# A change to a kernel

A Trainium2 kernel in raw Bass. Each change is traced through the code before it is run; then its result is given, and at the end why.

## The inputs

From the reference program:

~~~python
kernel_name = 'mk_macaron_d1_jaxref_r8_ac6f80'
~~~

The reference program's inputs, by name, type and shape:

~~~text
L0_attn_qkv: float32 [4, 1024, 128]
L0_attn_Wq: float32 [128, 128]
L0_attn_bq: float32 [128]
L0_attn_Wk: float32 [128, 32]
L0_attn_bk: float32 [32]
L0_attn_Wv: float32 [128, 32]
L0_attn_bv: float32 [32]
L0_attn_Wo: float32 [128, 128]
L0_attn_bo: float32 [128]
L0_attn_slopes: float32 [16]
L0_ffn_gate_w: float32 [8, 128]
L0_ffn_lb_bias: float32 [8]
L0_ffn_expert_gate_w: float32 [8, 64, 128]
L0_ffn_expert_up_w: float32 [8, 64, 128]
L0_ffn_expert_down_w: float32 [8, 128, 64]
L0_ffn_shared_gate_w: float32 [128, 128]
L0_ffn_shared_up_w: float32 [128, 128]
L0_ffn_shared_down_w: float32 [128, 128]
~~~

## The kernel

This version passes the check below. Parts that the changes do not touch are left out, as marked.

~~~python
from collections import namedtuple
from contextlib import ExitStack
import concourse.bass as bass
from concourse import mybir
F32 = mybir.dt.float32
BF16 = mybir.dt.bfloat16
ALU = mybir.AluOpType
ACT = mybir.ActivationFunctionType
AX = mybir.AxisListType
P = 128
BATCH, SEQ, DM = 4, 1024, 128
TILES = BATCH * SEQ // P
GT = 4
GN = GT * P
GROUPS = TILES // GT
HEADS, KVH, DH = 16, 4, 8
HPG = HEADS // KVH
UNITS = BATCH * KVH
EXPERTS, INTER = 8, 64
HT = (EXPERTS * INTER + 2 * INTER) // P
# ... lines 21 to 25 left out
RUNS = [(0, 3), (1, 2), (2, 1)]
PARTS = sum(n for _, n in RUNS)
# ... lines 28 to 30 left out
RG = 64
SLOTS = 2
assert K2 <= RG and HPG == 2 * SLOTS
LOADS = 6
STORES = len(RUNS) + PARTS
HEAD_ORDER = (0, 2, 1, 3)
HALF = 512
QT = HALF // P
# ... lines 39 to 41 left out
def pass1_pieces():
# ... lines 43 to 46 left out
    out += [(QT, h, 1, 0, HALF, False) for h in HEAD_ORDER]
    out += [(QT + 1, h, 2, HALF, 2 * P, True) for h in pairs]
    out += [(QT + 1, h, 1, 0, HALF, False) for h in HEAD_ORDER]
    for t in (2, 3):
        out += [(QT + t, h, 1, HALF, P * (t + 1), True) for h in HEAD_ORDER]
        out += [(QT + t, h, 1, 0, HALF, False) for h in HEAD_ORDER]
    return out
PIECES = pass1_pieces()
NP1 = len(PIECES)
FIRST_HALF = sum(t < QT for t, *_ in PIECES)
SECOND_STACK = PIECES.index((0, 0, 4, 0, P, True))
PER_STEP = [(2, 1, 0, 0), (0, 1, 1, 0), (0, 2, 2, 1), (0, 2, 0, 0), (0, 3, 0, 0), (0, 2, 0, 1),
            (0, 3, 1, 1), (1, 0, 2, 1), (0, 2, 0, 1), (0, 2, 0, 0), (1, 0, 2, 0), (2, 1, 0, 0)]
assert sum(map(sum, PER_STEP)) == NP1 and len(PER_STEP) == NSTEP
def part(s, k):
    start = sum(map(sum, PER_STEP[:s])) + sum(PER_STEP[s][:k])
    return range(start, start + PER_STEP[s][k])
RING, SBANK, OBANK = 3, 3, 7
# ... lines 65 to 72 stand in the diff
OT1_STEP = 4
OT0_STEP = 6
W0_STEP = 5
FFN_SEMS = ("ve", "rs", "nm", "nm2", "xn", "T", "xA", "gl", "lg", "sig", "sel", "mT", "mk", "G", "U", "sg", "h", "tot", "tops",
            "wds", "Y", "yT", "T2", "x", "ch_up", "ch_down", "ve2", "rs2", "xn2", "Tb", "xTb", "Q", "K", "V", "qf",
            "kf", "pq", "pk", "v", "dw0", "dw1", "out")
FfnSems = namedtuple("FfnSems", FFN_SEMS)
def after(eng, sem, value):
    if value > 0:
        eng.wait_ge(sem, value)
class Chain:
    def __init__(self, eng, sem):
        self.eng, self.sem = eng, sem
        self.base, self.n = 0, 0
    def at(self, base):
        self.base, self.n = base, 0
    def link(self, ins):
        self.n += 1
        ins.then_inc(self.sem, 1)
        self.eng.wait_ge(self.sem, self.base + self.n)
class Ring:
    def __init__(self):
        self.emptied = []
    def take(self, sem, value):
        n = len(self.emptied)
        self.emptied.append((sem, value))
        return n % RING, n
def over_groups(body):
    for c in range(GROUPS):
        body(c, c % 2, c == 0, c == GROUPS - 1)
# ... lines 103 to 105 left out
def macaron(nc, dram, out):
    ctx = ExitStack()
    with ctx:
        def sb(name, shape, dt=F32):
            return ctx.enter_context(nc.sbuf_tensor(name, shape, dt))
        def sem(name):
            return ctx.enter_context(nc.semaphore(name))
        ps = ctx.enter_context(nc.psum_tensor("ps", [P, 8, 512], F32))
# ... lines 114 to 133 left out
        wds = sb("wds", [P, HT, P])
# ... lines 135 to 137 left out
        wkv = sb("wkv", [P, 2 * KVH * DH])
# ... lines 139 to 147 left out
        h_all = sb("h_all", [P, GROUPS, HT, GN])
# ... lines 149 to 154 left out
        xn = sb("xn", [P, GT, P])
        xnT = sb("xnT", [P, 2, GN])
# ... lines 157 to 164 left out
        yT = sb("yT", [P, 2, GN])
# ... lines 166 to 170 left out
        v_all = sb("v_all", [P, UNITS, SEQ // P, DH])
# ... lines 172 to 175 left out
        vb = sb("vb", [P, 2, SEQ // P, 32])
        mx = sb("mx", [P, 2, 2, QT, HPG])
        mm_ = sb("mm_", [P, QT, HPG])
        wb = sb("wb", [P, 2, 2, SLOTS, QT], BF16)
        wt = sb("wt", [2 * HPG * QT, 2, P], BF16)
        osb = sb("osb", [P, 2, HALF])
        krows = osb[0:RG + BIAS_ROWS].rearrange("p a n -> p (a n)")
# ... lines 183 to 190 stand in the diff
        top = [choice[:, 7 * SW + n * TILES:7 * SW + n * TILES + TILES] for n in range(7)]
        at_rows = attn[0:HEADS].rearrange("p u t e -> p (u t e)").bitcast(BF16)\
            .rearrange("p (r n) -> p r n", n=SEQ)
        bias_st = at_rows[:, 0:6, :]
        bias_f = h_all[0:HEADS, GROUPS - 1, 0:2, :].rearrange("p a n -> p (a n)")
        bias_r = h_all[0:HEADS, GROUPS - 1, 2:4, :].rearrange("p a n -> p (a n)")
        small_loads = [(ident, "ident"), (gate_w, "gate_w"), (lb, "lb"), (rank, "rank")]
        const_loads = [(c128[:, P:8 * P], "masks"), (esel_f, "esel"), (slope[:, 0:1], "slopes"), (qpos, "qpos")]
        ffn_loads = [(wg, "wg"), (wu, "wu")]
        late_loads = [(wd, "wd"), (krows[0:BIAS_ROWS], "krows"), (krows[RG:RG + BIAS_ROWS], "krows"), (bq, "bq"), (bk, "bk"), (bv, "bv"), (bo, "bo"), (wq, "wq"),
                      (wkv, "wkv"), (wo, "wo")]
# ... lines 202 to 212 left out
        s_ks0 = sem("s_ks0")
        def ffn_sems(n):
            return FfnSems(*[sem(f"f{n}_{name}") for name in FFN_SEMS])
        f1, f2 = ffn_sems(1), ffn_sems(2)
        a_ld = [[sem("a_ld_first_even"), sem("a_ld_first_odd")], [sem("a_ld_second_even"), sem("a_ld_second_odd")]]
        a_vb = sem("a_vb")
        a_in = sem("a_in")
        a_out = sem("a_out")
        a_w = sem("a_w")
        a_wc = sem("a_wc")
        a_wd = [sem("a_wd_first"), sem("a_wd_second")]
        a_sc = sem("a_sc")
        a_ex = sem("a_ex")
        a_pv = sem("a_pv")
        a_ov = sem("a_ov")
        a_on = sem("a_on")
        a_ch = sem("a_ch")
        o_an, o_T, o_aT, o_y, o_x, o_bo = (sem(f"o_{n}") for n in ("an", "T", "aT", "y", "x", "bo"))
        block = ctx.enter_context(nc.Block())
        def xt(c):
# ... lines 233 to 238 stand in the diff
            def load(names, s):
                for dst, name in names:
                    sp.dma_start(dst[tuple(slice(None) for _ in dst.shape)], dram[name]).then_inc(s, 16)
            sp.dma_start(xt(0), xd[0]).then_inc(s_x[0], 16)
            sp.dma_start(xt(1), xd[1]).then_inc(s_x[1], 16)
            load(ffn_loads, s_w)
            for c in range(2, GROUPS):
                sp.dma_start(xt(c), xd[c]).then_inc(s_x[c], 16)
            load(const_loads, s_const)
            load(late_loads, s_late)
            sp.wait_ge(s_bst, 1)
            sp.dma_start(bias_scr[:, 0:2, :], bias_st[:, 0, None, :].broadcast_to([HEADS, 2, SEQ])).then_inc(s_bdma, 16)
            sp.dma_start(bias_scr[:, 2:5, :], bias_st[:, 1:4, :]).then_inc(s_bdma, 16)
            for n in range(2):
                sp.dma_start(bias_scr[:, 5 + 2 * n:7 + 2 * n, :],
                             bias_st[:, 4 + n, None, :].broadcast_to([HEADS, 2, SEQ])).then_inc(s_bdma, 16)
            sp.wait_ge(s_bdma, 16 * 4)
            def store_parts(c, b, half):
                sp.wait_ge(f1.pq, c + 1)
                sp.wait_ge(f1.pk, c + 1)
                par = half
                n = slice(half * GN, half * GN + GN)
                dw = f1.dw1 if half else f1.dw0
                r = 0
                for part, products in RUNS:
                    sp.dma_start(q_scr[b, :, r:r + products, n],
                                 qp[:, par, part, None, :].broadcast_to([P, products, GN])).then_inc(dw, 16)
                    for m in range(products):
                        sp.dma_start(k_scr[b, :, r + m, n].rearrange("k (t n) -> t k n", t=GT), kp[:, par, m])\
                            .then_inc(dw, 16)
                    r += products
            def load_stack(i, par, g, half):
                s = a_ld[half][par]
                n = slice(half * HALF, half * HALF + HALF)
                for r in range(2):
                    at, h0 = RG * r, SLOTS * r
                    sp.dma_start(qs[at:at + BIAS_ROWS, par, half, :, :],
                                 bias_scr[HPG * g + h0:HPG * g + h0 + SLOTS, :, n].rearrange("h r n -> r h n"))\
                        .then_inc(s, 16)
                    sp.dma_start(ks[at + BIAS_ROWS:at + K1, par, n], k_units[i, :, n]).then_inc(s, 16)
                    sp.dma_start(qs[at + BIAS_ROWS:at + K1, par, half, :, :],
                                 q_units[i, h0:h0 + SLOTS, :, n].rearrange("h m n -> m h n")).then_inc(s, 16)
            def load_maxima(i, par, j):
                sp.wait_ge(a_wc, 2 * i + j + 1)
                for r in range(2):
                    w = HPG * QT
# ... lines 285 to 303 stand in the diff
                sp.wait_ge(a_ex, NEXP * (i - 2) + SLOTS * 2 * QT)
                load_stack(i, g % 2, g, 0)
                sp.wait_ge(a_ex, NEXP * (i - 1))
                load_stack(i, g % 2, g, 1)
            def unit_loads(i, par, first, last):
                load_maxima(i, par, 1)
                if not last:
# ... lines 311 to 317 stand in the diff
                sp.wait_ge(f2.x, c + 1)
                sp.dma_start(od[c], xt(c)).then_inc(f2.out, 16)
            sp.wait_ge(f2.out, 16 * GROUPS)
        @block.gpsimd
        def _(pool):
            pool.memset(mhalf[:, :], -0.5)
            pool.memset(ones[:, :], 1.0)
            pool.memset(mask_w[:, 0:HALF - P], 0.0)
# ... lines 326 to 329 left out
            pool.memset(vb[:, :, :, DH:DH + 1], 1.0).then_inc(s_init, 1)
# ... lines 331 to 334 left out
            def rsqrt(c, par, ve_sem, xn_sem, rs_sem):
                pool.wait_ge(ve_sem, c + 1)
                after(pool, xn_sem, c - 1)
# ... lines 338 to 341 left out
            pool.wait_ge(f1.U, HT * GROUPS)
            over_groups(lambda c, par, first, last: rsqrt(c, par, f1.ve2, f1.xn2, f1.rs2))
            pool.wait_ge(s_late, 16 * len(late_loads))
            pool.wait_ge(f1.rs2, GROUPS)
            pool.wait_ge(f1.xn2, GROUPS)
# ... lines 347 to 351 left out
            def load_v(i, par):
                after(pool, a_pv, NSTEP * (i - 1))
                pool.tensor_copy(vb[:, par, :, 0:DH], v_all[:, i, :, :]).then_inc(a_vb, 1)
# ... lines 355 to 359 left out
            pool.wait_ge(f1.v, GROUPS)
# ... lines 361 to 365 left out
        def _(act):
            copy = ACT.Copy
            for dst, name in small_loads:
                act.dma_start(dst[:, :], dram[name]).then_inc(s_small, 16)
            def constants():
                act.wait_ge(s_init, 2)
                act.wait_ge(s_const, 16 * len(const_loads))
                act.activation(cb[:, :, :], c128[:, 0:7 * P].rearrange("p (a n) -> p a n", n=P), copy).then_inc(s_cb, 1)
                act.activation(mask_w[:, HALF - P:HALF], c128[:, 7 * P:8 * P], copy)
                act.activation(esel[0:EXPERTS, :], esel_f[:, :], copy).then_inc(s_cb, 1)
            def stack_constants():
                act.wait_ge(s_late, 16 * len(late_loads))
                act.activation(bqs[:, :], bq[:, :], copy, scale=QSCALE).then_inc(s_cb, 1)
                act.wait_ge(s_kz, 1)
                for r in range(2):
                    rows = slice(RG * r, RG * r + BIAS_ROWS)
                    for par in range(2):
                        act.activation(ks[rows, par, :], krows[rows, :], copy).then_inc(s_ks0, 1)
                act.wait_ge(s_cb, 3)
            def ln_apply(c, par, s_nm, s_T, s_xn):
                act.wait_ge(s_nm, c + 1)
                after(act, s_T, c)
                for t in range(GT):
                    ins = act.activation(xn[:, t, :], x[:, c * GT + t, :], ACT.Identity, bias=shift[:, par, t:t + 1],
                                         scale=rstd[:, par, t:t + 1])
                ins.then_inc(s_xn, 1)
            def ffn_up(f, load_constants):
                def silu(k, b):
                    act.wait_ge(f.G, k + 1)
                    after(act, f.h, k - 1)
                    act.activation(sg[:, b, :], bank(3 + b), ACT.Silu).then_inc(f.sg, 1)
                def front(c, par, first, last):
                    act.wait_ge(f.T, c + 1)
                    act.activation(xnT_all[:, c, :], bank(7 * par), copy).then_inc(f.xA, 1)
# ... lines 400 to 405 left out
                def mask_T(c, par):
                    act.wait_ge(f.mT, c + 1)
                    after(act, f.G, 0 if c < 2 else GROUPS + MT * (c - 1))
                    act.activation(maskT[0:EXPERTS, par, :], ps[0:EXPERTS, 2, 0:GN // 2].bitcast(BF16), copy)\
                       .then_inc(f.mk, 1)
                def routed_tiles(c, par, first, last):
                    for n in range(MT):
                        silu(GROUPS + MT * c + n, n % 2)
                        if n == 2 and not last:
                            mask_T(c + 1, 1 - par)
                ln_apply(0, 0, f.nm, f.T, f.xn)
                over_groups(front)
                act.wait_ge(f.lg, GROUPS)
                act.activation(sc, lg, ACT.Sigmoid).then_inc(f.sig, 1)
                for c in range(LATE_SHARED, GROUPS):
                    silu(c, c % 2)
                mask_T(0, 0)
                over_groups(routed_tiles)
            def ffn_down(f, qkv):
# ... lines 425 to 435 stand in the diff
                    after(act, f.dw1 if par else f.dw0, 8 * STORES * (c - par))
                    act.activation(qp[:, par, 0, :], bank(5), ACT.Identity, bias=bqs[:, 0:1], scale=QSCALE)
                    act.activation(qf[:, :], bank(5), ACT.Identity, bias=bqs[:, 0:1], scale=QSCALE)\
                       .then_inc(f.qf, 1)
                    act.wait_ge(f.K, c + 1)
                    after(act, f.pk, c)
                    act.activation(kp[:, par, 0, :], ps[:, 6, 0:P], ACT.Identity, bias=bk[:, 0:1])
                    act.activation(kf[:, :], ps[:, 6, 0:P], ACT.Identity, bias=bk[:, 0:1]).then_inc(f.kf, 1)
                def body(c, par, first, last):
                    if qkv and not first:
                        xn_T(c - 1, 1 - par)
                    if not last:
                        y_T(c + 1, 1 - par)
                    if qkv and not first:
                        qk(c - 1, 1 - par)
                    if qkv:
                        ln_apply(c, par, f.nm2, f.Tb, f.xn2)
                y_T(0, 0)
                over_groups(body)
                if qkv:
                    xn_T(GROUPS - 1, 1)
                    qk(GROUPS - 1, 1)
            def out_evac(i, j):
                act.wait_ge(a_pv, NSTEP * i + (QT if j == 0 else NSTEP))
                after(act, a_on, 2 * i + j - 1)
                act.activation(osb[:, j, :], bank(OBANK), copy).then_inc(a_ov, 1)
            def attention():
                def body(i, par, first, last):
                    for s, (j, kt) in enumerate(STEPS):
                        lo = max(0, kt - QT * j) * P
                        after(act, a_pv, NSTEP * i + s - PR_BUFS + 1)
                        for p in range(SLOTS):
                            m = SLOTS * s + p
                            act.wait_ge(a_sc, NEXP * i + m + 1)
                            b = SBANK + 2 * p
                            act.activation(pr[:, (NSTEP * i + s) % PR_BUFS, p:HPG:SLOTS, lo:HALF], ps[:, b:b + 2, lo:HALF], ACT.Exp)\
                               .then_inc(a_ex, 1)
                            if p == 0 and s == EV1_STEP and not first:
                                out_evac(i - 1, 1)
                            if p == 0 and s == EV0_STEP:
                                out_evac(i, 0)
                over_units(body)
                out_evac(UNITS - 1, 1)
            def out_proj():
                def body(c, par, first, last):
                    act.wait_ge(o_T, c + 1)
                    after(act, o_y, c - 1)
                    act.activation(yT[:, par, :], bank(par), copy).then_inc(o_aT, 1)
# ... lines 484 to 492 left out
        def _(dve):
# ... lines 494 to 505 left out
            def bias_rows(ch, step):
# ... lines 507 to 515 left out
                else:
                    part = step - 3
                    ins = dve.tensor_scalar(st[:, (0, 4, 5)[part], :], qpos[:, :], 0.0, slope[:, 4 + part:5 + part],
                                            V.mult, V.add)
                    if part == 2:
                        ins.then_inc(s_bst, 1)
                    else:
                        ch.link(ins)
            def ln_stats(c, par, ch, s_ve):
                dve.memset(idle[:, 0:1], 0.0)
                for t in range(GT):
                    ins = dve.bn_stats(stats[:, par, t, :], x[:, c * GT + t, :])
                ch.link(ins)
                dve.memset(idle[:, 1:2], 0.0)
                for t in range(GT):
                    ins = dve.bn_aggr(mv[:, par, t, :], stats[:, par, t, :])
                ch.link(ins)
                dve.tensor_scalar(ve[:, par, :], mv[:, par, :, 1], EPS, None, V.add).then_inc(s_ve, 1)
            def ln_shift(c, par, s_rs, s_xn, s_nm):
                after(dve, s_xn, c - 1)
                dve.wait_ge(s_rs, c + 1)
                dve.scalar_tensor_tensor(out=shift[:, par, :], in0=mv[:, par, :, 0], scalar=-1.0, in1=rstd[:, par, :],
                                         op0=V.mult, op1=V.mult).then_inc(s_nm, 1)
            def ffn_up(f, first_ffn):
                ch = Chain(dve, f.ch_up)
                LN_LINKS, TOP_LINKS = 2, 18
                def hidden(k, b, c, tile):
                    dve.wait_ge(f.U, k + 1)
                    dve.wait_ge(f.sg, k + 1)
                    dve.tensor_tensor(h_all[:, c, tile, :], bank(5 + b), sg[:, b, :], V.mult).then_inc(f.h, 1)
# ... lines 546 to 550 left out
                def finish(c, par):
# ... lines 552 to 554 left out
                    dve.tensor_tensor(lg[:, bass.ds(c * GT, GT), :],
                                      ps[:, 1 + par, 0:GT * EXPERTS].rearrange("p (t e) -> p t e", t=GT),
                                      lb[:, None, :].broadcast_to([P, GT, EXPERTS]), V.add).then_inc(f.lg, 1)
# ... lines 558 to 566 left out
                pick1, pick2, s2, eq, wt = pick
# ... lines 568 to 591 left out
                def mask(c, par):
                    after(dve, f.mT, c - 1)
                    dve.tensor_copy(unsel_g[:, par, :, :], unsel[:, bass.ds(c * GT, GT), :]).then_inc(f.sel, 1)
# ... lines 595 to 607 left out
                def scale_down():
# ... lines 609 to 615 left out
                    for k in range(2):
                        rows = slice(k * INTER, k * INTER + INTER)
                        ins = dve.tensor_copy(wrow[rows, :], wmean[rows, 0, k:EXPERTS:2])
# ... lines 619 to 621 left out
                    dve.tensor_scalar(wds[:, MT, :], wd[:, MT, :], 0.5, None, V.mult).then_inc(f.wds, 1)
# ... lines 623 to 638 left out
                ch.at(LN_LINKS * GROUPS)
                choose()
                slopes = slope_parts() if first_ffn else None
                over_groups(routed_tiles)
            def ffn_down(f, qkv):
                ch = Chain(dve, f.ch_down)
                LN_LINKS, SPLIT_LINKS = 2, 2
                LINKS = LN_LINKS + SPLIT_LINKS
                def split(c, par):
                    dve.wait_ge(f.qf, c + 1)
                    dve.tensor_tensor(qres, qf[:, :], qp[:, par, 0, :], V.subtract)
                    dve.wait_ge(f.kf, c + 1)
                    ch.link(dve.tensor_tensor(kres, kf[:, :], kp[:, par, 0, :], V.subtract))
                    dve.tensor_copy(qp[:, par, 1, :], qres)
                    ch.link(dve.tensor_copy(kp[:, par, 1, :], kres))
                    dve.tensor_tensor(qp[:, par, 2, :], qres, qp[:, par, 1, :], V.subtract).then_inc(f.pq, 1)
# ... lines 655 to 688 stand in the diff
                done = NP1 * i + n + 1
                b, at = ring.take(a_out, done)
                dve.wait_ge(a_in, at + 1)
                if w == P:
                    m = mx[:, :, 0, 0, h:h + SLOTS]
                else:
                    m = mx[:, t // QT, 0 if diag else 1, t % QT, h:h + per]
# ... lines 696 to 702 stand in the diff
                    src = ps[:, b, 0:per * w].rearrange("p (h w) -> p h w", h=per)
# ... lines 704 to 748 stand in the diff
                                reduce(i + 1, n)
                                if n == FIRST_HALF - 1:
                                    maxima(i + 1, 0)
                        if s == W1_STEP:
                            rows_out(i, par, 1)
                        if s == OT1_STEP and not first:
                            normalise(i - 1, 1)
                        if s == OT0_STEP:
                            normalise(i, 0)
                        if s == W0_STEP and not last:
                            rows_out(i + 1, 1 - par, 0)
                    if not last:
                        maxima(i + 1, 1)
                over_units(body)
                normalise(UNITS - 1, 1)
            def out_proj():
                def gather(c, b, half, par):
                    after(dve, o_T, c - 1)
# ... lines 767 to 769 left out
                def residual(c, par):
                    dve.wait_ge(o_y, c + 1)
                    dve.tensor_tensor(xt(c), xt(c), bank(2 + par).rearrange("p (t f) -> p t f", t=GT), V.add)\
# ... lines 773 to 780 left out
                residual(1, 1)
                for b in range(1, BATCH - 1):
                    gather(2 * b + 2, b + 1, 0, 0)
                    residual(2 * b, 0)
                    gather(2 * b + 3, b + 1, 1, 1)
                    residual(2 * b + 1, 1)
                residual(GROUPS - 2, 0)
# ... lines 788 to 795 stand in the diff
        @block.tensor
        def _(pe):
            def mm(o, l, r, start=True, stop=True):
                return pe.matmul(o, l, r, start=start, stop=stop, skip_group_check=True)
            def turn(src, b):
                for t in range(GT):
                    ins = pe.transpose(ps[:, b, t * P:(t + 1) * P], src(t), ident)
                return ins
            def ffn_up(f):
                def gate_and_up(k, b, tile, xT):
                    after(pe, f.sg, k - 1)
                    mm(bank(3 + b), wg[:, tile, :], xT, stop=False)
                    after(pe, f.h, k - 1)
                    mm(bank(5 + b), wu[:, tile, :], xT).then_inc(f.U, 1)
                def mask_gate(b, tile, mask):
                    mm(bank(3 + b), esel[:, tile * P:(tile + 1) * P], mask, start=False).then_inc(f.G, 1)
                def up(k, b, tile, xT, mask):
                    after(pe, f.sg, k - 1)
                    ins = mm(bank(3 + b), wg[:, tile, :], xT, stop=mask is None)
                    if mask is not None:
                        ins = mm(bank(3 + b), esel[:, tile * P:(tile + 1) * P], mask, start=False)
                    ins.then_inc(f.G, 1)
                    after(pe, f.h, k - 1)
                    mm(bank(5 + b), wu[:, tile, :], xT).then_inc(f.U, 1)
                def front(c, par, first, last):
                    pe.wait_ge(f.xn, c + 1)
                    after(pe, f.xA, c - 1)
                    turn(lambda t: xn[:, t, :], 7 * par).then_inc(f.T, 1)
# ... lines 824 to 829 left out
                    for t in range(GT):
                        ins = mm(ps[:, 1 + par, EXPERTS * t:EXPERTS * t + EXPERTS], xnT_all[:, c, t * P:(t + 1) * P],
                                 gate_w[:, :])
                    ins.then_inc(f.gl, 1)
                def mask_T(c, par):
# ... lines 835 to 837 left out
                    for t in range(GT):
                        ins = pe.transpose(o[:, t * P:(t + 1) * P], unsel_g[:, par, t, :], ident_b)
                    ins.then_inc(f.mT, 1)
                def routed_tiles(c, par, first, last):
                    late = 2 if first else 1
                    if first:
# ... lines 844 to 849 left out
                    for n in range(late, MT):
                        up(GROUPS + MT * c + n, n % 2, n, xnT_all[:, c, :], maskT[:, par, :])
                        if n == late and not last:
                            mask_T(c + 1, 1 - par)
                    if first:
                        pe.wait_ge(f.tot, 1)
                        mm(ps[:, 1, 0:2 * EXPERTS], ones[:, :], tot[:, :, :].rearrange("p w e -> p (w e)"))\
                            .then_inc(f.tops, 1)
                over_groups(front)
                for c in range(LATE_SHARED, GROUPS):
                    up(c, c % 2, MT, xnT_all[:, c, :], None)
# ... lines 861 to 873 stand in the diff
                    mm(bank(5), wq[:, :], xnT[:, par, :]).then_inc(f.Q, 1)
# ... lines 875 to 881 stand in the diff
                        ins = mm(ps[w * t:w * t + w, 6, 0:P], wkv[:, 0:w], xnT[:, par, t * P:(t + 1) * P])
# ... lines 883 to 915 stand in the diff
                if n >= RING:
                    pe.wait_ge(*ring.emptied[n - RING])
                return b
            def piece(i, n):
                t, h0, per, k0, w, diag = PIECES[n]
                par = i % 2
                at = RG * (h0 // SLOTS)
                b = slot(a_out, NP1 * i + n + 1)
                for k in range(per):
                    half, h = k // SLOTS, h0 % SLOTS + k % SLOTS
                    q0, key0 = (t + QT * half) * P, k0 + HALF * half
                    ins = mm(ps[:, b, k * w:k * w + w], qs[at:at + K1, par, q0 // HALF, h, q0 % HALF:q0 % HALF + P],
                             ks[at:at + K1, par, key0:key0 + w], start=k == 0, stop=per == 1)
                if per > 1:
                    o = ps[:, b, 0:per * w].rearrange("p (s n) -> p s n", s=per)
                    mask = mask_qk[at:at + RG, :, None, :].broadcast_to([RG, 2, per, P])
                    mm(o[:, :, w - P:w], spread[at:at + RG, 0, :], mask[:, 0], start=False)
                    ins = mm(o[:, :, w - RG:w], spread[at:at + RG, 1, :], mask[:, 1, :, RG:P], start=False)
                ins.then_inc(a_in, 1)
            def maxima_T(i, j):
                b = slot(a_wc, 2 * i + j + 1)
                pe.wait_ge(a_w, 2 * i + j + 1)
                pe.transpose(ps[0:2 * HPG * QT, b, 0:P // 2].bitcast(BF16), wb.rearrange("p r m s t -> p (r m s t)"),
                             ident_b).then_inc(a_in, 1)
            def out_T(i, j):
                b = slot(a_on, 2 * i + j + 1)
                pe.wait_ge(a_ov, 2 * i + j + 1)
                turn(lambda t: osb[:, j, t * P:(t + 1) * P], b).then_inc(a_in, 1)
            def score(i, s, p, par):
# ... lines 945 to 948 left out
                for r in range(2):
                    at = RG * r
                    ins = mm(ps[:, SBANK + 2 * p + r, lo:HALF], ks[at:at + K2, par, kt * P:(kt + 1) * P],
                             qs[at:at + K2, par, j, p, lo:HALF], stop=not diag)
                if diag:
                    for half, w in enumerate((RG, P)):
                        for r in range(2):
                            rows = slice(RG * r, RG * r + RG)
                            ins = mm(ps[:, SBANK + 2 * p + r, lo:lo + w], spread[rows, half, :],
                                     mask_kq[rows, half, 0:w], start=False)
                ins.then_inc(a_sc, 1)
            def times_v(i, s, par):
                j, kt = STEPS[s]
                lo = max(0, kt - QT * j) * P
                last = kt == QT * (j + 1) - 1
# ... lines 964 to 966 left out
                if kt == 0:
                    after(pe, a_ov, 2 * i + j)
                for h in range(HPG):
                    ins = mm(ps[32 * h:32 * h + 32, OBANK, lo:HALF], vb[:, par, kt, :],
                             pr[:, (NSTEP * i + s) % PR_BUFS, h, lo:HALF],
                             start=(kt == 0), stop=last)
                ins.then_inc(a_pv, 1)
            def attention():
# ... lines 975 to 984 stand in the diff
                def body(i, par, first, last):
                    def pieces(s, k):
                        for n in () if last else part(s, k):
                            if n == 0:
                                next_stack(i, par, 0)
                            if n == SECOND_STACK:
                                next_stack(i, par, 1)
                            piece(i + 1, n)
                    for s in range(NSTEP):
                        pieces(s, 0)
                        if s + 1 == QT:
                            pe.wait_ge(a_wd[1], 32 * (i + 1))
                        if s + 1 == NSTEP and not last:
                            pe.wait_ge(a_wd[0], 32 * (i + 2))
                        for p in range(SLOTS):
                            if s + 1 < NSTEP:
                                score(i, s + 1, p, par)
                            elif not last:
# ... lines 1003 to 1021 left out
            def out_proj():
                def attention_T(c, par):
                    pe.wait_ge(o_an, c + 1)
                    after(pe, o_aT, c - 1)
                    turn(lambda t: sg[:, par, t * P:(t + 1) * P], par).then_inc(o_T, 1)
                def body(c, par, first, last):
# ... lines 1028 to 1031 left out
                    for t in range(GT):
                        ins = mm(ps[:, 2 + par, t * P:(t + 1) * P], yT[:, par, t * P:(t + 1) * P], wo[:, :])
                    ins.then_inc(o_y, 1)
# ... lines 1035 to 1045 left out
def kernel(L0_attn_qkv, L0_attn_Wq, L0_attn_bq, L0_attn_Wk, L0_attn_bk, L0_attn_Wv, L0_attn_bv, L0_attn_Wo,
# ... lines 1047 to 1053 left out
    at = np.arange(P)
# ... lines 1055 to 1057 left out
    for n, (block, half) in enumerate([(m, half) for m in (ident, future_k.T, future_k) for half in range(2)]):
# ... lines 1059 to 1097 left out
~~~

## The check

Each version is built for the chip and then run in the instruction-level simulator with its race detector on. The run must end, and the outputs must be finite and agree with the reference within bounds. A version can fail by a data race, a semaphore race, a deadlock, NaN or inf, wrong values, a read of memory that it has not written, or a refusal by the build. The simulator fills memory that was never written with NaN and refuses most reads of bytes that still belong to an earlier tile.

## Change 1, to the kernel above

~~~diff
--- before.py
+++ after.py
@@ -65,8 +65,14 @@
 LAG, PR_BUFS = 2, 5
 BO_PARTS = 8
 LATE_SHARED = GROUPS - 4
-EARLY = [range(0, 3), range(3, 9), range(9, 10)]
-START_T = HPG + 10
+EARLY = [(0, 0), (0, 0), (0, 0), (0, 2), (2, 2), (2, 2), (2, 2), (2, 2)]
+assert len(EARLY) == GROUPS
+def early(c, k):
+    start = sum(map(sum, EARLY[:c])) + sum(EARLY[c][:k])
+    return range(start, start + EARLY[c][k])
+EARLY_END = sum(map(sum, EARLY))
+LAST_SPLIT = EARLY_END + 4
+assert FIRST_HALF <= early(GROUPS - 1, 1).start and LAST_SPLIT < NP1
 W1_STEP = 0
 EV1_STEP = 3
 EV0_STEP = QT + LAG
@@ -183,8 +189,7 @@
         rden = sb("rden", [P, QT * HPG])
         attn = sb("attn", [P, UNITS, SEQ // P, HPG * DH])
         pr = h_all[:, 0:PR_BUFS, 0:HPG, :]
-        masked = h_all[:, PR_BUFS, 0:HPG // 2, :].rearrange("p a n -> p (a n)").bitcast(BF16)\
-            .rearrange("p (a n) -> p a n", n=HALF)
+        masked = h_all[:, 0:2, HPG, :].bitcast(BF16)
         SW = TILES * EXPERTS
         choice = h_all[:, GROUPS - 1, 0:MT, :].rearrange("p a n -> p (a n)")
         lg, sc, *pick = [choice[:, n * SW:n * SW + SW].rearrange("p (t e) -> p t e", e=EXPERTS) for n in range(7)]
@@ -233,6 +238,10 @@
             return x[:, bass.ds(c * GT, GT), :]
         def bank(b):
             return ps[:, b, :]
+        def y_bank(qkv, par):
+            return 7 if qkv else par
+        def yT_bank(qkv, par):
+            return 3 if qkv else 2 + par
         @block.sync
         def _(sp):
             xd = dram["x"].rearrange("(c t p) f -> c p t f", t=GT, p=P)
@@ -285,19 +294,20 @@
                     sp.dma_start(qs[RG * r + K1:RG * r + K2, par, j, :, :],
                                  wt[w * r:w * r + w, j, :])\
                         .then_inc(a_wd[j], 16)
-            store_parts(0, 0, 0)
-            store_parts(1, 0, 1)
-            sp.wait_ge(f1.dw0, 16 * STORES)
-            sp.wait_ge(f1.dw1, 16 * STORES)
             sp.wait_ge(s_kz, 1)
             sp.wait_ge(s_ks0, 4)
-            for half in range(2):
-                load_stack(0, 0, 0, half)
+            store_parts(0, 0, 0)
+            sp.wait_ge(f1.dw0, 16 * STORES)
+            load_stack(0, 0, 0, 0)
+            store_parts(1, 0, 1)
+            sp.wait_ge(f1.dw1, 16 * STORES)
+            load_stack(0, 0, 0, 1)
             for half in range(2):
                 load_stack(1, 1, 1, half)
-            for b in range(1, BATCH):
-                store_parts(2 * b, b, 0)
-                store_parts(2 * b + 1, b, 1)
+            for c in range(2, GROUPS - 1):
+                store_parts(c, c // 2, c % 2)
+            load_maxima(0, 0, 0)
+            store_parts(GROUPS - 1, BATCH - 1, 1)
             sp.wait_ge(f1.dw0, 16 * STORES * BATCH)
             sp.wait_ge(f1.dw1, 16 * STORES * BATCH)
             def reload(i, g):
@@ -311,7 +321,6 @@
                     load_maxima(i + 1, 1 - par, 0)
                 if i + 2 < UNITS:
                     reload(i + 2, (i + 2) % KVH)
-            load_maxima(0, 0, 0)
             over_units(unit_loads)
             od = out.rearrange("(c t p) f -> c p t f", t=GT, p=P)
             for c in range(GROUPS):
@@ -425,11 +434,11 @@
                 def y_T(c, par):
                     act.wait_ge(f.Y, c + 1)
                     after(act, f.T2, c - 1)
-                    act.activation(yT[:, par, :], bank(par), copy).then_inc(f.yT, 1)
+                    act.activation(yT[:, par, :], bank(y_bank(qkv, par)), copy).then_inc(f.yT, 1)
                 def xn_T(c, par):
                     act.wait_ge(f.Tb, c + 1)
                     after(act, f.K, c - 1)
-                    act.activation(xnT[:, par, :], bank(4), copy).then_inc(f.xTb, 1)
+                    act.activation(xnT[:, par, :], bank(3), copy).then_inc(f.xTb, 1)
                 def qk(c, par):
                     act.wait_ge(f.Q, c + 1)
                     after(act, f.pq, c)
@@ -655,34 +664,32 @@
                     dve.tensor_tensor(kp[:, par, 2, :], kres, kp[:, par, 1, :], V.subtract).then_inc(f.pk, 1)
                 def values(c, b, half):
                     dve.wait_ge(f.V, c + 1)
-                    vin = ps[:, 7, 0:GT * KVH * DH].rearrange("p (t g d) -> p g t d", t=GT, g=KVH)
+                    vin = ps[:, 4, 0:GT * KVH * DH].rearrange("p (t g d) -> p g t d", t=GT, g=KVH)
                     bias = bv.rearrange("p (g d) -> p g d", g=KVH)[:, :, None, :].broadcast_to([P, KVH, GT, DH])
                     dve.tensor_tensor(v_all[:, KVH * b:KVH * b + KVH, GT * half:GT * half + GT, :], vin, bias, V.add)\
                        .then_inc(f.v, 1)
                 def body(c, par, first, last):
                     dve.wait_ge(f.T2, c + 1)
-                    dve.tensor_tensor(xt(c), xt(c), bank(2 + par).rearrange("p (t f) -> p t f", t=GT), V.add)\
-                       .then_inc(f.x, 1)
+                    y = bank(yT_bank(qkv, par)).rearrange("p (t f) -> p t f", t=GT)
+                    dve.tensor_tensor(xt(c), xt(c), y, V.add).then_inc(f.x, 1)
                     if qkv:
                         ch.at(0 if first else LINKS * c - SPLIT_LINKS)
                         dve.wait_ge(f.x, c + 1)
                         ln_stats(c, par, ch, f.ve2)
+                        early_maxima(early(c, 0))
                         ln_shift(c, par, f.rs2, f.xn2, f.nm2)
-                        if last:
-                            for n in EARLY[0]:
-                                reduce(0, n)
                         if not first:
                             split(c - 1, 1 - par)
                             values(c - 1, (c - 1) // 2, 1 - par)
-                if not qkv:
-                    over_groups(body)
-                    return
+                        early_maxima(early(c, 1))
+                def last_split():
+                    ch.at(LINKS * GROUPS - SPLIT_LINKS)
+                    split(GROUPS - 1, 1)
                 over_groups(body)
-                for n in EARLY[1]:
-                    reduce(0, n)
-                ch.at(LINKS * GROUPS - SPLIT_LINKS)
-                split(GROUPS - 1, 1)
-                values(GROUPS - 1, BATCH - 1, 1)
+                if qkv:
+                    rows_out(0, 0, 0)
+                    values(GROUPS - 1, BATCH - 1, 1)
+                return last_split
             ring = Ring()
             def reduce(i, n):
                 t, h, per, k0, w, diag = PIECES[n]
@@ -696,7 +703,8 @@
                 if diag and per == 1:
                     after(dve, a_out, done - HPG)
                     dve.memset(idle[:, 4 + h:5 + h], 0.0)
-                    dve.tensor_tensor_reduce(out=masked[:, h, 0:w], in0=ps[:, b, 0:w],
+                    junk = masked[:, h // 2, h % 2 * HALF:h % 2 * HALF + w]
+                    dve.tensor_tensor_reduce(out=junk, in0=ps[:, b, 0:w],
                                              in1=mask_w[:, HALF - w:HALF], scale=1.0, scalar=LOWEST,
                                              op0=V.add, op1=V.max, accum_out=m).then_inc(a_out, 1)
                 else:
@@ -704,45 +712,48 @@
                     if w == P:
                         src = ps[:, b, :].rearrange("p (j h w) -> p j h w", j=2, h=SLOTS)
                     dve.tensor_reduce(m, src, AX.X, V.max).then_inc(a_out, 1)
-            def attention():
-                ch = Chain(dve, a_ch)
-                def rows_out(i, par, j):
-                    b, at = ring.take(a_wc, 2 * i + j + 1)
-                    dve.wait_ge(a_in, at + 1)
-                    after(dve, a_wd[j], 32 * i)
-                    dve.tensor_copy(wt[:, j, :], ps[0:2 * HPG * QT, b, 0:P // 2].bitcast(BF16)).then_inc(a_wc, 1)
-                def maxima(i, j):
-                    dve.wait_ge(a_out, NP1 * i + (NP1 if j else FIRST_HALF))
-                    m = mx[:, 0, 0]
-                    if j:
-                        m = mm_[:, :, :]
-                        ch.link(dve.tensor_tensor(m, mx[:, 1, 0], mx[:, 1, 1], V.max))
-                    after(dve, a_wc, 2 * i + j)
-                    m = m.rearrange("p t (r s) -> p r s t", r=2)
-                    ch.link(dve.tensor_scalar(wb[:, :, 0, :, :], m, -1.0, None, V.mult))
-                    dve.scalar_tensor_tensor(out=wb[:, :, 1, :, :], in0=m, scalar=-1.0, in1=wb[:, :, 0, :, :],
-                                             op0=V.mult, op1=V.subtract).then_inc(a_w, 1)
+            links = Chain(dve, a_ch)
+            def rows_out(i, par, j):
+                b, at = ring.take(a_wc, 2 * i + j + 1)
+                dve.wait_ge(a_in, at + 1)
+                after(dve, a_wd[j], 32 * i)
+                dve.tensor_copy(wt[:, j, :], ps[0:2 * HPG * QT, b, 0:P // 2].bitcast(BF16)).then_inc(a_wc, 1)
+            def maxima(i, j):
+                dve.wait_ge(a_out, NP1 * i + (NP1 if j else FIRST_HALF))
+                m = mx[:, 0, 0]
+                if j:
+                    m = mm_[:, :, :]
+                    links.link(dve.tensor_tensor(m, mx[:, 1, 0], mx[:, 1, 1], V.max))
+                after(dve, a_wc, 2 * i + j)
+                m = m.rearrange("p t (r s) -> p r s t", r=2)
+                links.link(dve.tensor_scalar(wb[:, :, 0, :, :], m, -1.0, None, V.mult))
+                dve.scalar_tensor_tensor(out=wb[:, :, 1, :, :], in0=m, scalar=-1.0, in1=wb[:, :, 0, :, :],
+                                         op0=V.mult, op1=V.subtract).then_inc(a_w, 1)
+            def early_maxima(some):
+                for n in some:
+                    reduce(0, n)
+                    if n == FIRST_HALF - 1:
+                        maxima(0, 0)
+            def attention(last_split):
                 def normalise(i, j):
                     b, at = ring.take(a_on, 2 * i + j + 1)
                     after(dve, a_on, 2 * i + j)
                     dve.wait_ge(a_in, at + 1)
                     o = bank(b).rearrange("p (m e) -> p m e", m=QT * HPG)
-                    ch.link(dve.reciprocal(rden[:, :], o[:, :, DH]))
+                    links.link(dve.reciprocal(rden[:, :], o[:, :, DH]))
                     dve.tensor_tensor(
                         attn[:, i, QT * j:QT * j + QT, :].rearrange("p t (h d) -> p (t h) d", h=HPG),
                         o[:, :, 0:DH], rden[:, :, None].broadcast_to([P, QT * HPG, DH]), V.mult)\
                        .then_inc(a_on, 1)
-                for n in range(EARLY[1][-1] + 1, NP1):
+                for n in range(EARLY_END, NP1):
+                    if n == LAST_SPLIT:
+                        last_split()
                     reduce(0, n)
-                    if n == FIRST_HALF - 1:
-                        maxima(0, 0)
-                    if n == START_T:
-                        rows_out(0, 0, 0)
                 maxima(0, 1)
                 START_LINKS = 3
                 UNIT_LINKS = 2 + 3
                 def body(i, par, first, last):
-                    ch.at(START_LINKS + UNIT_LINKS * i - (0 if first else 1))
+                    links.at(START_LINKS + UNIT_LINKS * i - (0 if first else 1))
                     for s in range(NSTEP):
                         if not last:
                             for n in range(part(s, 0).start, part(s, 3).stop):
@@ -788,8 +799,8 @@
                 residual(GROUPS - 1, 1)
                 dve.wait_ge(o_x, GROUPS)
             ffn_up(f1, True)
-            ffn_down(f1, True)
-            attention()
+            last_split = ffn_down(f1, True)
+            attention(last_split)
             out_proj()
             ffn_up(f2, False)
             ffn_down(f2, False)
@@ -861,13 +872,23 @@
                 pe.wait_ge(s_cb, 2)
                 over_groups(routed_tiles)
             def ffn_down(f, qkv):
+                def early_pieces(some):
+                    for n in some:
+                        if n == 0:
+                            pe.wait_ge(a_ld[0][0], 16 * LOADS)
+                            pe.wait_ge(s_ks0, 4)
+                        if n == SECOND_STACK:
+                            pe.wait_ge(a_ld[1][0], 16 * LOADS)
+                        piece(0, n)
                 def down(c, par, transpose=False):
-                    after(pe, f.yT, c - 1)
+                    after(pe, f.yT, c if qkv else c - 1)
                     for i in range(HT):
-                        ins = mm(bank(par), wds[:, i, :], h_all[:, c, i, :], start=(i == 0), stop=(i == HT - 1))
+                        if transpose and i == HT // 2 + 1:
+                            xn_T(c - 2)
+                        if transpose and i == HT - 1:
+                            early_pieces(early(c - 1, 0))
+                        ins = mm(bank(y_bank(qkv, par)), wds[:, i, :], h_all[:, c, i, :], start=(i == 0), stop=(i == HT - 1))
                     ins.then_inc(f.Y, 1)
-                    if transpose:
-                        xn_T(c - 2)
                 def project(c, par):
                     pe.wait_ge(f.xTb, c + 1)
                     after(pe, f.qf, c)
@@ -875,7 +896,7 @@
                     w = KVH * DH
                     after(pe, f.v, c)
                     for t in range(GT):
-                        ins = mm(ps[:, 7, w * t:w * t + w], xnT[:, par, t * P:(t + 1) * P], wkv[:, w:2 * w])
+                        ins = mm(ps[:, 4, w * t:w * t + w], xnT[:, par, t * P:(t + 1) * P], wkv[:, w:2 * w])
                     ins.then_inc(f.V, 1)
                     after(pe, f.kf, c)
                     for t in range(GT):
@@ -883,33 +904,29 @@
                     ins.then_inc(f.K, 1)
                 def xn_T(c):
                     pe.wait_ge(f.xn2, c + 1)
-                    after(pe, f.xTb, c)
-                    turn(lambda t: xn[:, t, :], 4).then_inc(f.Tb, 1)
+                    pe.wait_ge(f.x, c + 1)
+                    turn(lambda t: xn[:, t, :], 3).then_inc(f.Tb, 1)
                 def body(c, par, first, last):
                     if not last:
                         down(c + 1, 1 - par, qkv and not first)
                     pe.wait_ge(f.yT, c + 1)
-                    after(pe, f.x, c - 1)
-                    turn(lambda t: yT[:, par, t * P:(t + 1) * P], 2 + par).then_inc(f.T2, 1)
+                    after(pe, f.x, c if qkv else c - 1)
                     if qkv and last:
                         xn_T(c - 1)
-                        pe.wait_ge(a_ld[0][0], 16 * LOADS)
-                        pe.wait_ge(s_ks0, 4)
-                        pe.wait_ge(f.x, GROUPS)
-                        for n in EARLY[0]:
-                            piece(0, n)
+                        early_pieces(early(c, 0))
+                    if qkv:
+                        after(pe, f.xTb, c)
+                    turn(lambda t: yT[:, par, t * P:(t + 1) * P], yT_bank(qkv, par)).then_inc(f.T2, 1)
                     if qkv and not first:
                         project(c - 1, 1 - par)
+                        early_pieces(early(c, 1))
                 pe.wait_ge(f.wds, 1)
                 down(0, 0)
                 over_groups(body)
                 if qkv:
+                    maxima_T(0, 0)
                     xn_T(GROUPS - 1)
-                    for n in EARLY[1]:
-                        piece(0, n)
                     project(GROUPS - 1, 1)
-                    for n in EARLY[2]:
-                        piece(0, n)
             ring = Ring()
             def slot(emptied_by, value):
                 b, n = ring.take(emptied_by, value)
@@ -975,10 +992,8 @@
                 def next_stack(i, par, half):
                     pe.wait_ge(a_ld[half][1 - par], 8 * LOADS * (i + 3 if par else i + 2))
                 pe.wait_ge(a_ld[1][0], 16 * LOADS)
-                for n in range(EARLY[2][-1] + 1, NP1):
+                for n in range(EARLY_END, NP1):
                     piece(0, n)
-                    if n == START_T:
-                        maxima_T(0, 0)
                 pe.wait_ge(a_wd[0], 32)
                 for p in range(SLOTS):
                     score(0, 0, p, 0)
~~~

### Trace

1. Hunks in order.
 - Constants: `EARLY` becomes eight pairs; `EARLY_END` and `LAST_SPLIT` are added.
 - `masked` moves from `h_all` group 5 to `h_all[:, 0:2, HPG, :]`.
 - `y_bank` and `yT_bank` are added.
 - Sync: stores, stack loads and `load_maxima(0, 0, 0)` are reordered.
 - Scalar: `y_T` reads bank 7 and `xn_T` bank 3 in the first FFN.
 - Vector: V is read from bank 4; reductions, `maxima(0, 0)` and `rows_out` move into `ffn_down`; the last split is deferred; the chain becomes `links`.
 - Tensor: transposes and pieces go inside `down`; V goes to bank 4; waits change on `f.yT`, `f.x`, `f.xTb`; `maxima_T(0, 0)` moves.

2. Constants. `PER_STEP` sums to 38, so NP1 = 38. The printed tail of `pass1_pieces` holds 4+2+4+16 = 26 pieces, leaving 12 in front, so FIRST_HALF = 12. The old code issued pieces 0 to 9 before waiting on `a_ld[1][0]`, which puts SECOND_STACK at 10. `EARLY` sums to 18 and LAST_SPLIT = 22. The ranges are c=3: (none; 0,1), c=4: (2,3; 4,5), c=5: (6,7; 8,9), c=6: (10,11; 12,13), c=7: (14,15; 16,17). The asserts give 12 <= 16 and 22 < 38.

3. `masked`. The view is [P, 2, 512] F32, seen as BF16 [P, 2, 1024]. `junk` for h = 3, w = 512 is row 1, columns 512 to 1023, inside the view. Could `down` still read these bytes? They belong to groups 0 and 1, tile 4. The first reduction runs in Vector body 3, after `dve.wait_ge(f.T2, 4)`, and T2 number 4 follows down(0) and down(1) on the Tensor queue, whose matmuls complete in program order. `pr` takes tiles 0 to 3 only. Reuse of one head's slice is four or more pieces apart and is held by `after(dve, a_out, done - HPG)`. Aliases in left-out lines cannot be checked.

4. Bank 7. down(c) waits `f.yT` >= c, which is the copy-out of group c-1. For c = 0 the earlier content is the front transpose of group 7, copied into `xnT_all`, which the Tensor engine has since read in the gate matmuls. `y_T(c)` waits Y >= c+1, carried by the last matmul of the group.

5. Bank 3 alternates between T2(c) and the xn transpose. Body(c) runs down(c+1) holding `xn_T(c-1)`, then T2(c).
 - `xn_T(c-1)` waits `f.x` >= c, so the residual add has read T2(c-1).
 - T2(c) waits `f.xTb` >= c, so the Scalar copy of xn(c-1) is done.
 - Body(0): T2(0) has no xTb wait, but `pe.wait_ge(f.yT, 1)` follows a Scalar instruction queued behind the last `silu`. The Trainium skill ("PSUM") calls that queue strict FIFO.
 - Last trip: `xn_T(6)`, pieces 14 and 15, xTb >= 7, T2(7); after the loop `xn_T(7)` waits x >= 8.

6. Banks 4, 5, 6. V(c) waits `f.v` >= c, Q waits `f.qf` >= c, K waits `f.kf` >= c. Bank 4's old reader is `silu`, and project(0) waits xTb >= 1, later on the Scalar queue.

7. Does work inside the accumulation in bank 7 break it? `xn_T` at i = 3 writes bank 3 and pieces at i = 4 write banks 0 to 2. The Trainium skill ("PSUM") confines the clearing by a first matmul to its own bank, so the partial sum survives. Each piece keeps one row offset `at`, so a piece never writes one bank from two row tiles.

8. Ring order. Tensor takes pieces 0..17, then `maxima_T(0, 0)` at index 18, then piece 18 at index 19. Vector takes reductions 0..17, `rows_out(0, 0, 0)` at 18, then reduction 18 at 19. These match. Banks 0 to 2 are unguarded for the first three takes, but their ffn_up readers on Scalar and Vector precede increments the Tensor engine has already waited on (x >= 3).

9. Can Tensor and Vector block each other?
 - Body(4), inside down(5): piece 3 waits a_out >= 1, reduction 0 at the end of Vector body 3. That needs qk(2), in Scalar body 3 behind y_T(4), which needs Y >= 5 from down(4). project(2) was also in Tensor body 3. All earlier.
 - Body(4), second part: piece 5 waits reduction 2, which follows T2(4), already issued.
 - Body(5): piece 7 waits reduction 4, after split(3) and so qk(3). That sits behind y_T(5), Y >= 6, from down(5) in body 4. Closed.
 - Body(7): piece 15 before T2(7) waits reduction 12, after split(5) and qk(5), behind y_T(7), Y >= 8, from down(7) in body 6. Piece 17 waits reduction 14, in Vector body 7 after T2(7).
 - Tail: `maxima_T` waits reduction 15 and a_w >= 1, both in the Vector loop. `rows_out` waits a_in >= 19. `values(7)` waits V >= 8 from project(7), which needs qf >= 7 and v >= 7, both from body 7. Pieces 18 to 21 follow, then `last_split` waits qk(7).

10. Sync queue. `s_kz` and `s_ks0` >= 4 are now waited before `store_parts(0)`. qk(2) needs dw0 >= 16*STORES; does that close a loop? `bqs` and the four `ks` rows are written in one Scalar routine, which qk(0) needs through `bqs`, so both semaphores come first. Piece 0 in body 3 needs stack 0 half 0, after split(0) in Vector body 1. Piece 10 in body 6 needs half 1, after split(1). qk(4) needs store 2, qk(6) stores up to 4, qk(7) dw1 >= 48*STORES (stores 1, 3, 5), all before the a_wc wait. `load_maxima(0, 0, 0)` waits a_wc >= 1, from `rows_out`, which precedes `last_split`. `store_parts(7)` then waits pq >= 8.

11. DMA data. `load_stack(0, 0, 0, 0)` reads only columns 0 to 511 of batch 0, written by store 0 and covered by dw0 >= 16*STORES; store 1 writes the other half. Unit 1's loads come after both. Loading half 1 while pieces 0 to 9 read half 0 touches different bytes. `load_maxima` writes partitions K1 to K2 while pieces read `at:at+K1`, also disjoint.

12. Chains. ch_down: body 0 uses 2 links; body c starts at 4c-2; body 7 ends at 30, and `last_split` starts at 32-2 = 30. `links`: one from `maxima(0, 0)`, two from `maxima(0, 1)`, total 3 = START_LINKS. `maxima(0, 1)` waits a_wc >= 1 before rewriting `wb`, already met.

13. Attention scores take banks 3 to 6, and bank 7 holds the output. Are qk(7)'s reads of banks 5 and 6 finished, now that the split is deferred? The Tensor engine must pass piece 37, held on reduction 34, which follows `last_split` at n = 22 with its qf >= 8 and kf >= 8 waits. Bank 4 is covered by `values(7)` before reduction 18, bank 3 by xTb >= 8, bank 7 by yT >= 8.

14. Second FFN. `y_bank` gives par, `yT_bank` 2+par, the waits stay at c-1 and `transpose` is false, so it equals the old program. `last_split` is returned and ignored. `reduce`, `piece` and `ring` are defined before `ffn_down` is called.

15. No fault is found. The riskiest access is bank 3 shared by two transposes, closed by `pe.wait_ge(f.x, c + 1)` and `after(pe, f.xTb, c)`; next is the deferred split, closed by reductions 22 and later standing in front of the first score. The remaining doubt is in unprinted aliases of `h_all` and the strided `bitcast`. The forecast is a pass.

Verdict before the run: it passes the check (chance of passing: 85 in 100).

### Result

The version passed the check. It also gave the right result on a Trainium2 chip.

## Why change 1 passed

A near version failed with a data race:

~~~text
PsumBankConflict: PSUM bank conflict (core 0): DVE READ(ps) and the earlier PE WRITE(ps) both use PSUM bank 6, partitions 0-31, and nothing orders them: the earlier instruction is PE instruction #423 and engine DVE is only synchronized with PE instructions through #422.
Prior Instruction I-6157 :  PE Matmult wait:S[f1_kf]>=7 out=[dt.float32@ps_set+3072:[[4096, 32], [1, 128]]] in=[dt.float32@xnT_set+512:[[1024, 128], [1, 128]], dt.float32@wkv_set:[[64, 128], [1, 32]]] start_tensor_calc=True stop_tensor_calc=True tile_size=(128, 32) tile_position=(0, 0) 
[cut]
~~~

From that version to this one (the hunks that bear on the fault; 2 others are left out):

~~~diff
--- before.py
+++ after.py
@@ -439,5 +439,5 @@
                     act.wait_ge(f.Tb, c + 1)
                     after(act, f.K, c - 1)
-                    act.activation(xnT[:, par, :], bank(4), copy).then_inc(f.xTb, 1)
+                    act.activation(xnT[:, par, :], bank(3), copy).then_inc(f.xTb, 1)
                 def qk(c, par):
                     act.wait_ge(f.Q, c + 1)
@@ -665,5 +665,5 @@
                 def values(c, b, half):
                     dve.wait_ge(f.V, c + 1)
-                    vin = ps[:, 6, P:2 * P].rearrange("p (t g d) -> p g t d", t=GT, g=KVH)
+                    vin = ps[:, 4, 0:GT * KVH * DH].rearrange("p (t g d) -> p g t d", t=GT, g=KVH)
                     bias = bv.rearrange("p (g d) -> p g d", g=KVH)[:, :, None, :].broadcast_to([P, KVH, GT, DH])
                     dve.tensor_tensor(v_all[:, KVH * b:KVH * b + KVH, GT * half:GT * half + GT, :], vin, bias, V.add)\
@@ -897,5 +897,5 @@
                     after(pe, f.v, c)
                     for t in range(GT):
-                        ins = mm(ps[:, 6, P + w * t:P + w * t + w], xnT[:, par, t * P:(t + 1) * P], wkv[:, w:2 * w])
+                        ins = mm(ps[:, 4, w * t:w * t + w], xnT[:, par, t * P:(t + 1) * P], wkv[:, w:2 * w])
                     ins.then_inc(f.V, 1)
                     after(pe, f.kf, c)
@@ -905,6 +905,6 @@
                 def xn_T(c):
                     pe.wait_ge(f.xn2, c + 1)
-                    after(pe, f.xTb, c)
-                    turn(lambda t: xn[:, t, :], 4).then_inc(f.Tb, 1)
+                    pe.wait_ge(f.x, c + 1)
+                    turn(lambda t: xn[:, t, :], 3).then_inc(f.Tb, 1)
                 def body(c, par, first, last):
                     if not last:
~~~

The place most easily broken is `values(GROUPS - 1, BATCH - 1, 1)`, which now runs before the deferred `last_split`. Inside the loop, `split(c - 1, 1 - par)` stands before `values(...)`. Its `dve.wait_ge(f.kf, c + 1)` shows that the K matmuls of that group are complete before V is read. For group 7 no such wait is left: the read waits only on `f.V` >= 8, while `project` goes straight on to K in bank 6.

The near version kept V at `ps[:, 6, P:2 * P]`. Its message names a PE write with `wait:S[f1_kf]>=7` at `ps_set+3072`, which is 6 * 512, so bank 6, against a DVE read synchronised only through PE #422. That is K of group 7. The DVE reader is likely `values` of group 7, and #422 likely the last V matmul. The columns differ, but the message counts the bank, and the Trainium skill ("PSUM") states the same rule by bank and quadrant.

Here V is written and read in `ps[:, 4, ...]`, so K touches another bank. Bank 4 is free because the xn transpose moved to `bank(3)`. There `pe.wait_ge(f.x, c + 1)` holds it behind the residual read. In bank 4, `after(pe, f.v, c)` guards the next V. The first score comes behind pieces that wait on reductions placed after `values` of group 7.

The trace in hindsight. Steps 6 and 13 decided the bank 4 part: V waits on `f.v`, and `values(7)` comes before reduction 18. None of them is false. The gap is that no step notes that `values(7)` lost the `f.kf` wait in front of it, so the one pair that the near version broke, V read against K write, was closed only by listing the banks apart. Step 15 ranked bank 3 riskiest. Its second choice, the deferred split, is where the near fault arises, but it was examined there for the scores and not for K. Step 2 inferred twelve pieces and SECOND_STACK = 10 partly from left-out lines. Step 3 and step 15 left the `h_all` aliases and the strided `bitcast` open; the pass shows no fault from them in this run.

To carry over. When a consumer step is deferred past another read, list the semaphore waits it made for its neighbours, and check that no write once ordered by them shares a PSUM bank and quadrant with that read, even at other columns.
